# A change to a kernel

A Trainium2 kernel in raw Bass. Each change is traced through the code before it is run; then its result is given, and at the end why.

## The inputs

The reference program's inputs, by name, type and shape:

~~~text
r_x: float32 [1024, 2048]
ids: int32 [1024, 4]
tbl_0: float32 [1000, 4]
tbl_1: float32 [1000000, 4]
tbl_2: float32 [1000, 4]
tbl_3: float32 [1000000, 4]
W_top1: float32 [2560, 512]
b_top1: float32 [512]
W_top2: float32 [512, 256]
b_top2: float32 [256]
W_top3: float32 [256, 1]
L0_rec_er_W1: float32 [2048, 2048]
L0_rec_er_b1: float32 [2048]
L0_rec_er_g1: float32 [2048]
L0_rec_er_be1: float32 [2048]
L0_rec_er_W2: float32 [2048, 2048]
L0_rec_er_b2: float32 [2048]
L0_rec_ei_W1: float32 [2048, 2048]
L0_rec_ei_b1: float32 [2048]
L0_rec_ei_g1: float32 [2048]
L0_rec_ei_be1: float32 [2048]
L0_rec_ei_W2: float32 [2048, 2048]
L0_rec_ei_b2: float32 [2048]
L0_rec_Wq_r: float32 [512, 512]
L0_rec_bq_r: float32 [512]
L0_rec_Wq_i: float32 [512, 512]
L0_rec_bq_i: float32 [512]
L0_rec_Wk_r: float32 [512, 512]
L0_rec_bk_r: float32 [512]
L0_rec_Wk_i: float32 [512, 512]
L0_rec_bk_i: float32 [512]
L0_rec_Wv_r: float32 [512, 512]
L0_rec_bv_r: float32 [512]
L0_rec_Wv_i: float32 [512, 512]
L0_rec_bv_i: float32 [512]
L0_rec_Wo_r: float32 [512, 512]
L0_rec_bo_r: float32 [512]
L0_rec_Wo_i: float32 [512, 512]
L0_rec_bo_i: float32 [512]
L0_rec_int_Wr: float32 [4, 512, 512]
L0_rec_int_Wi: float32 [4, 512, 512]
L0_rec_meas_Mr: float32 [512, 512]
L0_rec_meas_Mi: float32 [512, 512]
L0_rec_post_W: float32 [512, 512]
L0_rec_post_b: float32 [512]
L0_rec_post_g: float32 [512]
L0_rec_post_be: float32 [512]
~~~

## The kernel

This version passes the check below. Parts that the changes do not touch are left out, as marked.

~~~python
from contextlib import ExitStack
import concourse.bass as bass
from concourse import mybir
F32 = mybir.dt.float32
F32R = mybir.dt.float32r
BF16 = mybir.dt.bfloat16
I32 = mybir.dt.int32
U32 = mybir.dt.uint32
ACT = mybir.ActivationFunctionType
ALU = mybir.AluOpType
AX_X = mybir.AxisListType.X
P = 128
B = 1024
IN = 2048
D = 512
NT = 4
H = 8
HD = D // H
BANK = 512
KT = IN // P
DK = D // P
GROUP = 4
CB = 128
CHUNKS = B // CB
TOK = CB * NT
# ... lines 26 to 30 left out
    def sb(self, name, shape, dt=F32):
        return self.ctx.enter_context(self.nc.sbuf_tensor(self.prefix + name, shape, dt))
    def psum(self, name, shape):
        return self.ctx.enter_context(self.nc.psum_tensor(self.prefix + name, shape, F32))
    def sem(self, name):
        return self.ctx.enter_context(self.nc.semaphore(self.prefix + name))
def encoders(nc, io, scratch, keep):
    W1_GROUPS, TOP, GROUPS = 8, 8, 17
    RING = 4
    SLOTS = 4
    EARLY = RING - 1
    HALF = B // 2
    with ExitStack() as ctx:
# ... lines 44 to 48 left out
        w_hi = m.sb("w_hi", [P, RING, D], F32R)
        w_lo = m.sb("w_lo", [P, RING, D], F32R)
# ... lines 51 to 53 left out
        bias = m.sb("bias", [P, GROUPS * GROUP])
# ... lines 55 to 66 left out
        bank_free = m.sem("bank_free")
# ... lines 68 to 73 left out
        squared = m.sem("squared")
        summed = m.sem("summed")
        stored = m.sem("stored")
# ... lines 77 to 106 left out
        def _(pool):
# ... lines 108 to 112 left out
            nc.gpsimd.affine_select(out=keep["ident"][:, :], in_=keep["ident"][:, :],
                                    compare_op=ALU.not_equal, fill=1.0, base=0,
                                    pattern=[[-1, P]], channel_multiplier=1).then_inc(pool_set, 1)
# ... lines 116 to 147 left out
        def _(act):
# ... lines 149 to 159 left out
            def evacuate(g, with_stats):
                act.activation(group_bias[:, :], bias[:, bass.ds(g * GROUP, GROUP)], ACT.Copy).then_inc(bias_set, 1)
                act.wait_ge(bias_set, g + 1)
                for b in range(8):
                    act.wait_ge(bank_ready, 8 * g + b + 1)
                    if with_stats:
                        if not isinstance(g, int) or b >= 2:
                            act.wait_ge(summed, 16 * g + 2 * b - 3)
                        act.activation(square[:, b % 2, :], acc[:, b, :], ACT.Square,
                                       bias=group_bias[:, b // 2:b // 2 + 1]).then_inc(squared, 1)
                    if not isinstance(g, int) or g > 0:
                        act.wait_ge(stored, 128 * g)
                    act.activation(out_stage[:, b, :], acc[:, b, :], ACT.Identity,
                                   bias=group_bias[:, b // 2:b // 2 + 1]).then_inc(bank_free, 1)
            def make_h(e, k):
                act.wait_ge(norm_done, KT * e + k + 1)
                act.activation(src_stage[:, k % SLOTS, :], src_stage[:, k % SLOTS, :], ACT.Gelu,
                               scale=ln_g[:, e * KT + k:e * KT + k + 1],
                               bias=ln_b[:, e * KT + k:e * KT + k + 1]).then_inc(gelu_done, 1)
# ... lines 179 to 228 left out
        def _(dve):
# ... lines 230 to 237 left out
            def add_stats(g, e):
                for b in range(8):
# ... lines 240 to 245 left out
                    dve.wait_ge(bank_free, 8 + 8 * g + b + 1)
                    if not isinstance(g, int) or b >= 2:
                        dve.wait_ge(summed, 16 * g + 2 * b - 2)
                    dve.tensor_tensor(stats[:, e, 0, half], stats[:, e, 0, half], out_stage[:, b, :],
                                      ALU.add).then_inc(summed, 1)
            def normalise(e, k):
                dve.wait_ge(src_in[k % SLOTS], 16 * (KT // SLOTS * (e + 1) + k // SLOTS + 1))
                dve.tensor_tensor(src_stage[:, k % SLOTS, :], src_stage[:, k % SLOTS, :], stats[:, e, 0, :],
                                  ALU.subtract).then_inc(centred, 1)
                dve.wait_ge(centred, KT * e + k + 1)
                dve.tensor_tensor(src_stage[:, k % SLOTS, :], src_stage[:, k % SLOTS, :], stats[:, e, 1, :],
                                  ALU.mult).then_inc(norm_done, 1)
# ... lines 258 to 265 left out
            for e in range(2):
                with dve.Fori(max(4 * e, 1), 4 * e + 4) as g:
# ... lines 268 to 272 left out
            for e in range(2):
                both = lambda i: acc[:, 4 * e + 2 * i:4 * e + 2 * i + 2, :].rearrange("p h n -> p (h n)")
                dve.wait_ge(stats_mm, 4 * e + 4)
                dve.tensor_copy(stats[:, e, 0, :], both(0)).then_inc(stats_dve, 1)
                dve.wait_ge(stats_dve, 4 * e + 1)
                dve.tensor_tensor(src_stage[:, e, :], stats[:, e, 0, :], stats[:, e, 0, :],
                                  ALU.mult).then_inc(stats_dve, 1)
                dve.wait_ge(stats_dve, 4 * e + 2)
                dve.tensor_tensor(stats[:, e, 1, :], both(1), src_stage[:, e, :],
                                  ALU.subtract).then_inc(stats_dve, 1)
                dve.wait_ge(stats_dve, 4 * e + 3)
                dve.tensor_scalar(stats[:, e, 1, :], stats[:, e, 1, :], 0.0, LN_EPS, ALU.max,
                                  ALU.add).then_inc(stats_dve, 1)
# ... lines 286 to 289 left out
            for e in range(2):
# ... lines 291 to 306 left out
                with dve.Fori(g + 1, g + 4) as g:
# ... lines 308 to 314 left out
        def _(pe):
            def gemm(g, source):
                for k in range(KT):
                    if not isinstance(g, int):
# ... lines 319 to 322 left out
                    for mt in range(GROUP):
                        hi = w_hi[:, k % RING, mt * P:(mt + 1) * P]
                        lo = w_lo[:, k % RING, mt * P:(mt + 1) * P]
                        for h in range(2):
                            if k == 0:
                                pe.wait_ge(bank_free, 8 * g + 2 * mt + h + 1)
                            cols = slice(h * HALF, (h + 1) * HALF)
                            pe.matmul(acc[:, 2 * mt + h, :], hi, src_hi[:, k, cols], start=k == 0, stop=False)
                            pe.matmul(acc[:, 2 * mt + h, :], hi, src_lo[:, k, cols], start=False, stop=False)
                        for h in range(2):
                            cols = slice(h * HALF, (h + 1) * HALF)
                            last = pe.matmul(acc[:, 2 * mt + h, :], lo, src_hi[:, k, cols],
                                             start=False, stop=k == KT - 1)
                            if k == KT - 1:
                                last.then_inc(bank_ready, 1)
                    if k < KT - 1:
                        last.then_inc(w_used, 1)
            with pe.Fori(0, W1_GROUPS) as g:
                gemm(g, 0)
            pe.wait_ge(summed, 16 * W1_GROUPS)
            pe.wait_ge(bank_free, 8 * W1_GROUPS + 8)
# ... lines 344 to 348 left out
                                  stats[:, e, i, h * HALF:(h + 1) * HALF], start=True, stop=True
                                  ).then_inc(stats_mm, 1)
            pe.wait_ge(stats_dve, 7)
            gemm(TOP, 0)
            with pe.Fori(TOP + 1, TOP + 5) as g:
                gemm(g, 1)
            with pe.Fori(TOP + 5, GROUPS) as g:
                gemm(g, 2)
# ... lines 357 to 363 stand in the diff
        stage = m.sb("stage", [P, 4, D])
        w_hi = m.sb("w_hi", [P, 6, DK, D], F32R)
# ... lines 366 to 385 stand in the diff
        tile_in = [m.sem(f"tile_in{i}") for i in range(4)]
# ... lines 387 to 396 stand in the diff
        shifted = m.sem("shifted")
        exp_done = m.sem("exp_done")
# ... lines 399 to 409 stand in the diff
        def w_place(t):
            return t + DK if t < DK else t + 2 * DK
        def s_place(c, t):
# ... lines 413 to 418 stand in the diff
            sp.sem_inc(stored[1], 16)
            sp.dma_start(qk_bias[:, :, :], io["b_qk"]).then_inc(w_bias_in, 16)
            sp.dma_start(v_bias[:, :], io["b_v"]).then_inc(w_bias_in, 16)
            def load_w(t):
                sp.wait_ge(split_done, w_place(t) - 3)
                sp.dma_start(stage[:, t % 4, :], io["w_qkv"][t]).then_inc(tile_in[t % 4], 16)
            def load(c, tiles):
                for t in tiles:
                    e, kt = t // DK, t % DK
                    if s_place(c, t) is None:
                        sp.wait_ge(split_done, W_TILES + 8 * c + t - 3)
                    elif s_place(c, t) >= 4:
                        sp.wait_ge(split_done, s_place(c, t) - 3)
                    src = s_src[9 + 4 * e:13 + 4 * e, kt, :, bass.ds(c * CB, CB)].rearrange("n p b -> p n b")
# ... lines 433 to 439 stand in the diff
                load_w(t)
            load(0, range(DK, 2 * DK))
            for t in range(DK, W_TILES):
                load_w(t)
            with sp.Fori(0, CHUNKS - 1) as c:
                load(c + 1, range(0, 6))
                store(c, 0)
                load(c + 1, range(6, 8))
                for blk in range(1, BLK):
                    store(c, blk)
            for blk in range(BLK):
                store(CHUNKS - 1, blk)
            for i in range(2):
# ... lines 453 to 481 stand in the diff
            def split_s(c, t):
                if s_place(c, t) is None:
# ... lines 484 to 522 stand in the diff
                    for t in range(4 * DK, W_TILES):
                        split_w(t)
# ... lines 525 to 548 stand in the diff
                split_w(t)
            for t in range(DK, 2 * DK):
                split_s(0, t)
            for t in range(DK, 4 * DK):
                split_w(t)
            chunk(0, False)
            with act.Fori(1, CHUNKS - 1) as c:
                chunk(c, False)
# ... lines 557 to 567 stand in the diff
                                  w_hi[:, t // DK, t % DK, :].bitcast(F32), ALU.subtract).then_inc(split_done, 1)
            def split_s(c, t):
                if s_place(c, t) is None:
# ... lines 571 to 616 stand in the diff
                wide_total = total[:, :].unsqueeze(2).broadcast_to([P, H * BLK, NT])
                evacuate(c, 0)
                if s_place(c, 0) is not None:
                    for t in range(4 * DK, W_TILES):
                        split_w(t)
# ... lines 622 to 654 stand in the diff
                split_w(t)
            for t in range(DK, 2 * DK):
# ... lines 657 to 676 stand in the diff
                            pe.wait_ge(split_done, W_TILES + 8 * c + DK * e + kt + 1)
                        elif mt == 0:
                            pe.wait_ge(split_done, w_place(DK * j + kt) + 1)
                        hi = w_hi[:, j, kt, mt * P:(mt + 1) * P]
                        lo = w_lo[:, j, kt, mt * P:(mt + 1) * P]
                        pe.matmul(ps[:, j, :], hi, s_hi[:, e, kt, :], start=kt == 0, stop=False)
# ... lines 683 to 739 stand in the diff
                project(c, 0)
# ... lines 741 to 760 stand in the diff
        w_hi = m.sb("w_hi", [P, 2, DK, D], F32R)
        w_lo = m.sb("w_lo", [P, 2, DK, D], F32R)
        x_hi = m.sb("x_hi", [P, 2, DK, TOK], F32R)
        x_lo = m.sb("x_lo", [P, 2, DK, TOK], F32R)
        out_st = m.sb("out_st", [P, 2, NT, DK, CB])
        int_stage = m.sb("int_stage", [P, 2, 2, D])
        bias = m.sb("bias", [P, 2, DK])
        ps = m.psum("ps", [P, 8, BANK])
# ... lines 769 to 772 left out
        split_done = m.sem("split_done")
        ready = m.sem("ready")
        free = m.sem("free")
        stored = [m.sem(f"stored{i}") for i in range(2)]
# ... lines 777 to 780 left out
        src, dst = scratch["mixed"], scratch["attn"]
        w_stage = lambda r: out_st[:, r, :, :, :].rearrange("p n k b -> p n (k b)")
        def place(c, r):
            return 2 * (r + 1) if isinstance(c, int) and c == 0 else 2 * c + r + 3
        @block.sync
        def _(sp):
            sp.dma_start(bias[:, :, :], io["b_o"]).then_inc(bias_in, 16)
            def load(c):
                for r in range(2):
                    if isinstance(c, int) and c == 0:
                        sp.dma_start(w_stage(r), io["w_o"][r]).then_inc(w_in[r], 16)
                    else:
                        sp.wait_ge(split_done, 2 * c + r + 1)
                    for odd in range(2):
                        for blk in range(NT):
                            sp.dma_start(stage[odd * HD:(odd + 1) * HD, r, :, blk * P:(blk + 1) * P],
                                         src[c, blk, r * HD:(r + 1) * HD, odd::2, :]).then_inc(tile_in[r], 16)
            def store(c):
                for r in range(2):
                    sp.wait_ge(free, 8 * c + 4 * r + 12)
                    sp.dma_start(dst[c, r].rearrange("n p x -> p n x"),
                                 out_st[:, r, :, :, :].rearrange("p n k b -> p n (k b)")).then_inc(stored[r], 16)
            sp.sem_inc(stored[0], 16)
            sp.sem_inc(stored[1], 16)
            load(0)
            with sp.Fori(0, AHEAD) as c:
# ... lines 807 to 815 left out
            for r in range(2):
                sp.wait_ge(stored[r], 16 * (CHUNKS + 1))
        @block.scalar
        def _(act):
            act.sem_inc(free, 8)
            act.wait_ge(bias_in, 16)
            def split_x(c, r):
                act.wait_ge(tile_in[r], 128 * (c + 1))
                act.activation(x_hi[:, r, :, :], stage[:, r, :, :], ACT.Identity).then_inc(hi_done, 1)
            def evacuate(c, r):
# ... lines 826 to 833 stand in the diff
                act.activation(w_hi[:, r, :, :], w_stage(r), ACT.Identity).then_inc(hi_done, 1)
                split_x(0, r)
            with act.Fori(0, CHUNKS - 1) as c:
                for r in range(2):
                    evacuate(c, r)
                    split_x(c + 1, r)
            for r in range(2):
                evacuate(CHUNKS - 1, r)
        @block.vector
        def _(dve):
            def split_x(c, r):
                dve.wait_ge(hi_done, place(c, r))
                dve.tensor_tensor(x_lo[:, r, :, :], stage[:, r, :, :], x_hi[:, r, :, :].bitcast(F32),
                                  ALU.subtract).then_inc(split_done, 1)
            def split_int(c, i):
                tile = (slice(None), bass.ds(2 * c + i, 1), slice(None), slice(None))
                staged = int_stage[:, i:i + 1, :, :]
                dve.wait_ge(int_in[i], 16 * c + 16)
                dve.tensor_scalar(int_w["hi"][tile], staged, 1.0, None, ALU.mult).then_inc(int_hi, 1)
                dve.wait_ge(int_hi, 2 * c + i + 1)
                dve.tensor_tensor(int_w["lo"][tile], staged, int_w["hi"][tile].bitcast(F32),
                                  ALU.subtract).then_inc(int_split, 1)
            dve.sem_inc(int_split, 2)
            for r in range(2):
                dve.wait_ge(hi_done, place(0, r) - 1)
                dve.tensor_tensor(w_lo[:, r, :, :], w_stage(r), w_hi[:, r, :, :].bitcast(F32),
                                  ALU.subtract).then_inc(split_done, 1)
# ... lines 861 to 863 left out
            with dve.Fori(1, AHEAD) as c:
# ... lines 865 to 871 left out
        def _(pe):
            def chunk(c):
                for r in range(2):
                    pe.wait_ge(split_done, place(c, r))
                    for mt in range(DK):
                        pe.wait_ge(free, 8 * c + 4 * r + mt + 1)
                        for kt in range(DK):
                            hi = w_hi[:, r, kt, mt * P:(mt + 1) * P]
                            lo = w_lo[:, r, kt, mt * P:(mt + 1) * P]
                            pe.matmul(ps[:, 4 * r + mt, :], hi, x_hi[:, r, kt, :], start=kt == 0, stop=False)
                            pe.matmul(ps[:, 4 * r + mt, :], hi, x_lo[:, r, kt, :], start=False, stop=False)
                            last = pe.matmul(ps[:, 4 * r + mt, :], lo, x_hi[:, r, kt, :], start=False,
                                             stop=kt == DK - 1)
                        last.then_inc(ready, 1)
            chunk(0)
            with pe.Fori(1, CHUNKS) as c:
                chunk(c)
def interference(nc, io, scratch, keep, int_w):
    RE, IM, NEG = range(3)
# ... lines 891 to 896 left out
    with ExitStack() as ctx:
        m = Mem(nc, ctx, "int_")
        stage = m.sb("stage", [P, 2, 2, D])
# ... lines 900 to 910 left out
        ps = m.psum("ps", [P, 8, BANK])
        slot = lambda p: sup if p % 2 else prod
# ... lines 913 to 916 left out
        HALF, HC = B // 2, CHUNKS // 2
# ... lines 918 to 952 left out
        stored = m.sem("stored")
# ... lines 954 to 956 left out
        turned = m.sem("turned")
# ... lines 958 to 1037 left out
                nc.gpsimd.tensor_tensor(m_of("lo", t), stage[:, t % 2, :, :], m_of("hi", t).bitcast(F32),
                                        ALU.subtract).then_inc(meas_split, 1)
# ... lines 1040 to 1087 left out
        def _(act):
            act.sem_inc(free, NT)
            def split_attn(c, n):
# ... lines 1091 to 1097 left out
                act.activation(a_lo[:, n % 2, NEG, :], a_lo[:, n % 2, IM, :].bitcast(F32), ACT.Identity,
                               scale=-1.0).then_inc(neg_done, 1)
# ... lines 1100 to 1119 left out
            def negate():
                act.wait_ge(x_hi_done, 2)
                act.activation(x_of("hi", NEG), x_of("hi", IM).bitcast(F32), ACT.Identity,
                               scale=-1.0).then_inc(x_hi_done, 1)
                act.wait_ge(x_split, 2)
                act.activation(x_of("lo", NEG), x_of("lo", IM).bitcast(F32), ACT.Identity,
                               scale=-1.0).then_inc(x_neg, 1)
# ... lines 1127 to 1133 left out
            def begin_weights(c, p):
                act.wait_ge(cosine, N_PAIRS * c + p + 1)
                for a, b, first in terms(p):
                    if first:
                        act.wait_ge(units, NT * c + b + 1)
                        act.activation(inv[:, b, :], slot(p)[:, 0, :], ACT.Identity, scale=s_now[:, a, b:b + 1],
                                       bias=s_now[:, b, b:b + 1]).then_inc(begun, 1)
# ... lines 1141 to 1200 left out
        def _(dve):
# ... lines 1202 to 1243 left out
            def apply(c, first, tokens, k):
                some = slice(first, first + tokens)
# ... lines 1246 to 1266 left out
                        dve.tensor_tensor(x_of("lo", part), ps[:, 4 * part:4 * part + 4, :],
                                          x_of("hi", part).bitcast(F32), ALU.subtract).then_inc(x_split, 1)
# ... lines 1269 to 1305 left out
        def _(pe):
# ... lines 1307 to 1311 left out
            with pe.Fori(0, CHUNKS) as c:
                for n in range(NT):
# ... lines 1314 to 1318 left out
                    for kt in range(DK):
                        cols = slice(kt * CB, (kt + 1) * CB)
# ... lines 1321 to 1356 left out
def head(nc, io, scratch, keep):
    HALF = B // 2
    HC = HALF // CB
    RE, IM, NEG = range(3)
# ... lines 1361 to 1366 left out
        w_hi = m.sb("w_hi", [P, W_TILES, D], F32R)
        w_lo = m.sb("w_lo", [P, W_TILES, D], F32R)
# ... lines 1369 to 1381 left out
        bias = m.sb("bias", [P, 5, DK])
        mean_w = m.sb("mean_w", [P, P])
        ps = m.psum("ps", [P, 8, BANK])
# ... lines 1385 to 1392 left out
        turned = m.sem("turned")
# ... lines 1394 to 1418 left out
        stored = m.sem("stored")
# ... lines 1420 to 1634 left out
            def turn(part):
                for kt in range(DK):
                    for c in range(HC):
                        last = pe.transpose(ps[:, 4 * part + kt, c * P:(c + 1) * P],
                                            sup[:, c, part, kt * P:(kt + 1) * P], keep["ident"][:, :])
                last.then_inc(turned, 1)
# ... lines 1641 to 1705 left out
def build(nc, io):
    scratch = {
        "pre": nc.dram_tensor("pre", (17, GROUP, P, B), F32).ap(),
        "mixed": nc.dram_tensor("mixed", (CHUNKS, NT, P, H, P), F32).ap(),
        "attn": nc.dram_tensor("attn", (CHUNKS, 2, NT, P, DK * CB), F32).ap(),
        "amp": nc.dram_tensor("amp", (DK, P, B // 2), F32).ap(),
        "sup": nc.dram_tensor("sup", (CHUNKS, P, 2, D), F32).ap(),
# ... lines 1713 to 1715 left out
        keep = {
            "ident": m.sb("ident", [P, P]),
            "ids": m.sb("ids", [P, CHUNKS, NT], I32),
            "strength": m.sb("strength", [P, CHUNKS * NT * NT]),
        }
# ... lines 1721 to 1770 left out
~~~

## The check

Each version is built for the chip and then run in the instruction-level simulator with its race detector on. The run must end, and the outputs must be finite and agree with the reference within bounds. A version can fail by a data race, a semaphore race, a deadlock, NaN or inf, wrong values, a read of memory that it has not written, or a refusal by the build. The simulator fills memory that was never written with NaN and refuses most reads of bytes that still belong to an earlier tile.

## Change 1, to the kernel above

~~~diff
--- before.py
+++ after.py
@@ -357,7 +357,8 @@
 def attention(nc, io, scratch, keep):
     QR, QI, KR, KI, VR, VI = range(6)
     BLK = TOK // P
-    SB = P // NT
+    QUAD = 32
+    QB = QUAD // NT
     W_TILES = 6 * DK
     with ExitStack() as ctx:
         m = Mem(nc, ctx, "att_")
@@ -366,20 +367,19 @@
         w_lo = m.sb("w_lo", [P, 6, DK, D], F32R)
         s_hi = m.sb("s_hi", [P, 2, DK, TOK], F32R)
         s_lo = m.sb("s_lo", [P, 2, DK, TOK], F32R)
-        q1 = m.sb("q1", [P, 2, 2, TOK])
-        q2 = m.sb("q2", [P, 2, 2, TOK])
-        kk = m.sb("kk", [P, 2, 2, TOK])
+        q = m.sb("q", [P, 2, 2, TOK])
+        kk = m.sb("kk", [P, 2, 2, 2, TOK])
         val = m.sb("val", [P, BLK, H, 2, HD])
-        sq_r = m.sb("sq_r", [P, 2 * BLK, P])
-        sq_i = m.sb("sq_i", [P, 2 * BLK, P])
-        mask = m.sb("mask", [P, SB, NT])
+        sq = m.sb("sq", [P, 2, 2 * BLK, 2, QUAD])
+        mask = m.sb("mask", [P, QB])
         prob = m.sb("prob", [P, H, BLK, NT])
         peak = m.sb("peak", [P, H * BLK])
         total = m.sb("total", [P, H * BLK])
-        wide = m.sb("wide", [P, H, P])
-        wide_t = m.sb("wide_t", [P, H, P])
+        wide = m.sb("wide", [P, H * BLK, QUAD])
+        wide_t = m.sb("wide_t", [P, H, BLK, P])
         out_st = m.sb("out_st", [P, 2, H, P])
         qk_bias = m.sb("qk_bias", [P, 4, DK])
+        neg_bias = m.sb("neg_bias", [P, DK])
         v_bias = m.sb("v_bias", [P, H])
         ps = m.psum("ps", [P, 8, BANK])
         w_bias_in = m.sem("w_bias_in")
@@ -387,10 +387,9 @@
         hi_done = m.sem("hi_done")
         split_done = m.sem("split_done")
         gemm_ready = m.sem("gemm_ready")
-        even_free = m.sem("even_free")
-        odd_free = m.sem("odd_free")
+        bank_free = [m.sem(f"bank_free{i}") for i in range(4)]
         scores_done = m.sem("scores_done")
-        score_free = m.sem("score_free")
+        squared = m.sem("squared")
         extracted = m.sem("extracted")
         chain = m.sem("chain")
         root_done = m.sem("root_done")
@@ -399,11 +398,13 @@
         prob_ready = m.sem("prob_ready")
         wide_ready = m.sem("wide_ready")
         turned = m.sem("turned")
-        turned_out = m.sem("turned_out")
         mixed = m.sem("mixed")
         mixed_out = m.sem("mixed_out")
         stored = [m.sem(f"stored{i}") for i in range(2)]
         mask_set = m.sem("mask_set")
+        wide_t_set = m.sem("wide_t_set")
+        neg_set = m.sem("neg_set")
+        val_ready = m.sem("val_ready")
         block = ctx.enter_context(nc.Block())
         s_src = scratch["pre"]
         out = scratch["mixed"]
@@ -413,6 +414,12 @@
             if isinstance(c, int) and c == 0:
                 return t if t < DK else t + DK
             return None
+        def first(c):
+            return isinstance(c, int) and c == 0
+        def in_tokens(t):
+            return t.rearrange("p (n g b) -> p g n b", n=NT, b=QB)
+        def tokens(t):
+            return t.rearrange("p (g n b) -> p g n b", n=NT, b=QB)
         @block.sync
         def _(sp):
             sp.sem_inc(stored[0], 16)
@@ -433,7 +440,7 @@
                     sp.dma_start(stage[:, t % 4, :].rearrange("p (n b) -> p n b", n=NT),
                                  src).then_inc(tile_in[t % 4], 16)
             def store(c, blk):
-                sp.wait_ge(mixed_out, BLK * c + blk + 2)
+                sp.wait_ge(mixed_out, BLK * c + blk + 1)
                 sp.dma_start(out[c, blk], out_st[:, blk % 2, :, :]).then_inc(stored[blk % 2], 16)
             load(0, range(DK))
             for t in range(DK):
@@ -453,29 +460,13 @@
                 sp.wait_ge(stored[i], 16 * (1 + CHUNKS * BLK // 2))
         @block.gpsimd
         def _(pool):
-            pool.sem_inc(wide_ready, 1)
-            nc.gpsimd.memset(mask[:, :, :], 1.0).then_inc(mask_set, 1)
-            pool.wait_ge(mask_set, 1)
-            nc.gpsimd.affine_select(out=mask[:, :, :], in_=mask[:, :, :], compare_op=ALU.is_ge, fill=0.0,
-                                    base=0, pattern=[[-NT, SB], [0, NT]], channel_multiplier=1).then_inc(mask_set, 1)
-            pool.wait_ge(mask_set, 2)
-            nc.gpsimd.affine_select(out=mask[:, :, :], in_=mask[:, :, :], compare_op=ALU.is_ge, fill=0.0,
-                                    base=NT - 1, pattern=[[NT, SB], [0, NT]], channel_multiplier=-1
-                                    ).then_inc(mask_set, 1)
-            pool.wait_ge(mask_set, 3)
-            with pool.Fori(0, CHUNKS) as c:
-                for blk in range(BLK):
-                    pool.wait_ge(prob_ready, c + 1)
-                    pool.wait_ge(turned, BLK * c + blk + 1)
-                    nc.gpsimd.tensor_tensor(
-                        wide[:, :, :].rearrange("p h (b n) -> p h b n", n=NT),
-                        prob[:, :, blk, :].unsqueeze(2).broadcast_to([P, H, SB, NT]),
-                        mask[:, :, :].unsqueeze(1).broadcast_to([P, H, SB, NT]), ALU.mult).then_inc(wide_ready, 1)
+            nc.gpsimd.memset(wide_t[:, :, :, :], 0.0).then_inc(wide_t_set, 1)
         @block.scalar
         def _(act):
-            act.sem_inc(odd_free, 2)
-            act.sem_inc(turned_out, 1)
+            act.sem_inc(bank_free[QI], 1)
+            act.sem_inc(bank_free[KI], 1)
             act.wait_ge(w_bias_in, 32)
+            act.activation(neg_bias[:, :], qk_bias[:, KI, :], ACT.Identity, scale=-1.0).then_inc(neg_set, 1)
             def split_w(t):
                 act.wait_ge(tile_in[t % 4], 16 * (w_place(t) // 4 + 1))
                 act.activation(w_hi[:, t // DK, t % DK, :], stage[:, t % 4, :], ACT.Identity).then_inc(hi_done, 1)
@@ -484,39 +475,39 @@
                     act.wait_ge(tile_in[t % 4], 16 * (W_TILES // 4 + 2 * c + t // 4 + 1))
                 else:
                     act.wait_ge(tile_in[t % 4], 16 * (s_place(c, t) // 4 + 1))
-                act.activation(s_hi[:, t // DK, t % DK, :].rearrange("p (b n) -> p b n", n=NT),
-                               stage[:, t % 4, :].rearrange("p (n b) -> p b n", n=NT),
+                act.activation(tokens(s_hi[:, t // DK, t % DK, :]), in_tokens(stage[:, t % 4, :]),
                                ACT.Identity).then_inc(hi_done, 1)
             def evacuate(c, mt):
-                act.wait_ge(gemm_ready, 24 * c + 4 * mt + 2)
-                act.wait_ge(scores_done, 4 * c + mt + 1)
+                act.wait_ge(gemm_ready, 24 * c + 4 * mt + QI + 1)
+                if not first(c) or mt >= 2:
+                    act.wait_ge(scores_done, 4 * c + mt - 1)
                 slot = mt % 2
                 for h in range(2):
                     rows = slice(h * HD, (h + 1) * HD)
-                    b = qk_bias[rows, QI, mt:mt + 1]
-                    act.activation(q1[HD:P, slot, h, :], ps[rows, QI, :], ACT.Identity, bias=b)
+                    last = act.activation(q[HD:P, slot, h, :], ps[rows, QI, :], ACT.Identity,
+                                          bias=qk_bias[rows, QI, mt:mt + 1])
+                last.then_inc(bank_free[QI], 1)
+                act.wait_ge(gemm_ready, 24 * c + 4 * mt + KI + 1)
                 for h in range(2):
                     rows = slice(h * HD, (h + 1) * HD)
-                    b = qk_bias[rows, QI, mt:mt + 1]
-                    last = act.activation(q2[0:HD, slot, h, :], ps[rows, QI, :], ACT.Identity, bias=b)
-                last.then_inc(odd_free, 1)
-                act.wait_ge(gemm_ready, 24 * c + 4 * mt + 4)
+                    act.activation(kk[HD:P, slot, h, 0, :], ps[rows, KI, :], ACT.Identity,
+                                   bias=qk_bias[rows, KI, mt:mt + 1])
                 for h in range(2):
                     rows = slice(h * HD, (h + 1) * HD)
-                    last = act.activation(kk[HD:P, slot, h, :], ps[rows, KI, :], ACT.Identity,
-                                          bias=qk_bias[rows, KI, mt:mt + 1])
-                last.then_inc(odd_free, 1)
+                    last = act.activation(kk[0:HD, slot, h, 1, :], ps[rows, KI, :], ACT.Identity, scale=-1.0,
+                                          bias=neg_bias[rows, mt:mt + 1])
+                last.then_inc(bank_free[KI], 1)
             def square(c, mt):
-                act.wait_ge(scores_done, 4 * c + mt + 3)
-                act.wait_ge(extracted, 4 * c + mt + 1)
-                act.activation(sq_r[:, :, :], ps[:, 4:6, :].rearrange("p a (k n) -> p (a k) n", k=BLK), ACT.Square)
-                act.activation(sq_i[:, :, :], ps[:, 6:8, :].rearrange("p a (k n) -> p (a k) n", k=BLK),
-                               ACT.Square).then_inc(score_free, 1)
-            def evacuate_v(c, blk):
-                act.wait_ge(gemm_ready, 24 * c + 16 + 2 * blk + 2)
-                act.activation(val[:, blk, :, 1, :],
-                               ps[:, (2 * blk + 1) % 4, :].rearrange("p (h d) -> p h d", h=H),
-                               ACT.Copy).then_inc(odd_free, 1)
+                act.wait_ge(scores_done, 4 * c + mt + 1)
+                if not first(c) or mt >= 2:
+                    act.wait_ge(extracted, 4 * c + mt - 1)
+                act.activation(sq[:, mt % 2, :, :, :].rearrange("p x r t -> p (x r t)"), ps[:, 4 + mt, :],
+                               ACT.Square).then_inc(squared, 1)
+            def evacuate_v(c, v):
+                act.wait_ge(gemm_ready, 24 * c + 16 + v + 1)
+                act.activation(val[:, v % BLK, :, v // BLK, :], ps[:, v % 4, :].rearrange("p (h d) -> p h d", h=H),
+                               ACT.Copy).then_inc(bank_free[v % 4], 1)
+                act.sem_inc(val_ready, 1)
             def chunk(c, last_chunk):
                 evacuate(c, 0)
                 if s_place(c, 0) is not None:
@@ -525,24 +516,24 @@
                 for mt in range(1, 4):
                     evacuate(c, mt)
                     square(c, mt - 1)
-                act.wait_ge(mixed, BLK * c + 1)
                 evacuate_v(c, 0)
+                evacuate_v(c, 1)
                 square(c, 3)
                 act.wait_ge(shifted, 2 * c + 1)
                 act.activation(prob[:, :, :, :], prob[:, :, :, :], ACT.Sqrt).then_inc(root_done, 1)
-                evacuate_v(c, 1)
+                evacuate_v(c, 2)
                 act.wait_ge(shifted, 2 * c + 2)
                 act.activation(prob[:, :, :, :], prob[:, :, :, :], ACT.Exp, scale=HD ** -0.5).then_inc(exp_done, 1)
-                evacuate_v(c, 2)
                 evacuate_v(c, 3)
-                for blk in range(BLK):
-                    act.wait_ge(turned, BLK * c + blk + 2)
-                    act.wait_ge(mixed, BLK * c + blk + 1)
-                    act.activation(wide_t[:, :, :], ps[:, 4:6, :].rearrange("p a (h n) -> p (a h) n", n=P),
-                                   ACT.Copy).then_inc(turned_out, 1)
-                    if not last_chunk:
-                        for t in range(2 * blk, 2 * blk + 2):
-                            split_s(c + 1, t)
+                if not last_chunk:
+                    for t in range(DK):
+                        split_s(c + 1, t)
+                for v in range(BLK, 2 * BLK):
+                    evacuate_v(c, v)
+                if not last_chunk:
+                    for t in range(DK, 2 * DK):
+                        split_s(c + 1, t)
+            act.wait_ge(neg_set, 1)
             for t in range(DK):
                 split_s(0, t)
             for t in range(DK):
@@ -557,11 +548,11 @@
             chunk(CHUNKS - 1, True)
         @block.vector
         def _(dve):
-            dve.sem_inc(even_free, 2)
-            dve.sem_inc(extracted, 1)
-            dve.sem_inc(mixed_out, 1)
+            dve.sem_inc(bank_free[QR], 1)
+            dve.sem_inc(bank_free[KR], 1)
+            dve.tensor_reduce(mask[:, :], keep["ident"][:, :].rearrange("p (g b) -> p b g", b=QB), AX_X,
+                              ALU.add).then_inc(mask_set, 1)
             dve.wait_ge(w_bias_in, 32)
-            dve.wait_ge(mask_set, 3)
             def split_w(t):
                 dve.wait_ge(hi_done, w_place(t) + 1)
                 dve.tensor_tensor(w_lo[:, t // DK, t % DK, :], stage[:, t % 4, :],
@@ -571,46 +562,46 @@
                     dve.wait_ge(hi_done, W_TILES + 8 * c + t + 1)
                 else:
                     dve.wait_ge(hi_done, s_place(c, t) + 1)
-                dve.tensor_tensor(s_lo[:, t // DK, t % DK, :].rearrange("p (b n) -> p b n", n=NT),
-                                  stage[:, t % 4, :].rearrange("p (n b) -> p b n", n=NT),
-                                  s_hi[:, t // DK, t % DK, :].bitcast(F32).rearrange("p (b n) -> p b n", n=NT),
-                                  ALU.subtract).then_inc(split_done, 1)
+                dve.tensor_tensor(tokens(s_lo[:, t // DK, t % DK, :]), in_tokens(stage[:, t % 4, :]),
+                                  tokens(s_hi[:, t // DK, t % DK, :].bitcast(F32)), ALU.subtract).then_inc(split_done, 1)
             def evacuate(c, mt):
-                dve.wait_ge(gemm_ready, 24 * c + 4 * mt + 1)
-                dve.wait_ge(scores_done, 4 * c + mt + 1)
+                dve.wait_ge(gemm_ready, 24 * c + 4 * mt + QR + 1)
+                if not first(c) or mt >= 2:
+                    dve.wait_ge(scores_done, 4 * c + mt - 1)
                 slot = mt % 2
                 for h in range(2):
                     rows = slice(h * HD, (h + 1) * HD)
-                    dve.tensor_scalar(q1[0:HD, slot, h, :], ps[rows, QR, :], qk_bias[rows, QR, mt:mt + 1],
+                    last = dve.tensor_scalar(q[0:HD, slot, h, :], ps[rows, QR, :], qk_bias[rows, QR, mt:mt + 1],
+                                             None, ALU.add)
+                last.then_inc(bank_free[QR], 1)
+                dve.wait_ge(gemm_ready, 24 * c + 4 * mt + KR + 1)
+                for h in range(2):
+                    rows = slice(h * HD, (h + 1) * HD)
+                    dve.tensor_scalar(kk[0:HD, slot, h, 0, :], ps[rows, KR, :], qk_bias[rows, KR, mt:mt + 1],
                                       None, ALU.add)
                 for h in range(2):
                     rows = slice(h * HD, (h + 1) * HD)
-                    last = dve.tensor_scalar(q2[HD:P, slot, h, :], ps[rows, QR, :], qk_bias[rows, QR, mt:mt + 1],
-                                             -1.0, ALU.add, ALU.mult)
-                last.then_inc(even_free, 1)
-                dve.wait_ge(gemm_ready, 24 * c + 4 * mt + 3)
-                for h in range(2):
-                    rows = slice(h * HD, (h + 1) * HD)
-                    last = dve.tensor_scalar(kk[0:HD, slot, h, :], ps[rows, KR, :], qk_bias[rows, KR, mt:mt + 1],
+                    last = dve.tensor_scalar(kk[HD:P, slot, h, 1, :], ps[rows, KR, :], qk_bias[rows, KR, mt:mt + 1],
                                              None, ALU.add)
-                last.then_inc(even_free, 1)
+                last.then_inc(bank_free[KR], 1)
             def extract(c, mt):
-                dve.wait_ge(score_free, 4 * c + mt + 1)
-                dve.tensor_tensor(sq_r[:, :, :], sq_r[:, :, :], sq_i[:, :, :], ALU.add).then_inc(chain, 1)
+                both = sq[:, mt % 2, :, :, :]
+                real = both[:, :, 0, :].rearrange("p x (n b) -> p x n b", b=QB)
+                dve.wait_ge(squared, 4 * c + mt + 1)
+                dve.tensor_tensor(both[:, :, 0, :], both[:, :, 0, :], both[:, :, 1, :], ALU.add).then_inc(chain, 1)
                 dve.wait_ge(chain, 11 * c + 2 * mt + 1)
-                dve.tensor_tensor(sq_r[:, :, :], sq_r[:, :, :],
-                                  mask[:, :, :].rearrange("p b n -> p (b n)").unsqueeze(1).broadcast_to(
-                                      [P, 2 * BLK, P]), ALU.mult).then_inc(chain, 1)
+                dve.tensor_tensor(real, real, mask[:, :].unsqueeze(1).unsqueeze(1).broadcast_to(
+                    [P, 2 * BLK, NT, QB]), ALU.mult).then_inc(chain, 1)
                 dve.wait_ge(chain, 11 * c + 2 * mt + 2)
-                if mt == 0:
-                    dve.wait_ge(wide_ready, BLK * c + 1)
-                dve.tensor_reduce(prob[:, 2 * mt:2 * mt + 2, :, :].rearrange("p h k n -> p (h k) n"),
-                                  sq_r[:, :, :].rearrange("p x (b n) -> p x n b", n=NT),
+                dve.tensor_reduce(prob[:, 2 * mt:2 * mt + 2, :, :].rearrange("p h k n -> p (h k) n"), real,
                                   AX_X, ALU.add).then_inc(extracted, 1)
-            def evacuate_v(c, blk):
-                dve.wait_ge(gemm_ready, 24 * c + 16 + 2 * blk + 1)
-                dve.tensor_copy(val[:, blk, :, 0, :],
-                                ps[:, (2 * blk) % 4, :].rearrange("p (h d) -> p h d", h=H)).then_inc(even_free, 1)
+            def out_blk(c, blk):
+                dve.wait_ge(mixed, BLK * c + blk + 1)
+                dve.wait_ge(stored[blk % 2], 16 * (2 * c + blk // 2 + 1))
+                pair = 4 + 2 * (blk % 2)
+                dve.tensor_tensor(out_st[:, blk % 2, :, :],
+                                  ps[:, pair:pair + 2, :].rearrange("p a (h n) -> p (a h) n", n=P),
+                                  v_bias[:, :].unsqueeze(2).broadcast_to([P, H, P]), ALU.add).then_inc(mixed_out, 1)
             def chunk(c, last_chunk):
                 flat = prob[:, :, :, :].rearrange("p h k n -> p (h k) n")
                 wide_peak = peak[:, :].unsqueeze(2).broadcast_to([P, H * BLK, NT])
@@ -622,33 +613,36 @@
                 for mt in range(1, 4):
                     evacuate(c, mt)
                     extract(c, mt - 1)
-                dve.wait_ge(mixed, BLK * c + 1)
-                evacuate_v(c, 0)
                 extract(c, 3)
-                dve.wait_ge(extracted, 4 * c + 5)
+                dve.wait_ge(extracted, 4 * c + 4)
                 dve.tensor_scalar(flat, flat, EPS, None, ALU.add).then_inc(shifted, 1)
-                evacuate_v(c, 1)
                 dve.wait_ge(root_done, c + 1)
                 dve.tensor_reduce(peak[:, :], flat, AX_X, ALU.max).then_inc(chain, 1)
                 dve.wait_ge(chain, 11 * c + 9)
                 dve.tensor_tensor(flat, flat, wide_peak, ALU.subtract).then_inc(shifted, 1)
-                evacuate_v(c, 2)
                 dve.wait_ge(exp_done, c + 1)
                 dve.tensor_reduce(total[:, :], flat, AX_X, ALU.add).then_inc(chain, 1)
                 dve.wait_ge(chain, 11 * c + 10)
                 dve.reciprocal(total[:, :], total[:, :]).then_inc(chain, 1)
                 dve.wait_ge(chain, 11 * c + 11)
                 dve.tensor_tensor(flat, flat, wide_total, ALU.mult).then_inc(prob_ready, 1)
-                evacuate_v(c, 3)
+                dve.wait_ge(prob_ready, c + 1)
+                dve.tensor_tensor(wide[:, :, :].rearrange("p x (n b) -> p x n b", b=QB),
+                                  flat.unsqueeze(3).broadcast_to([P, H * BLK, NT, QB]),
+                                  mask[:, :].unsqueeze(1).unsqueeze(1).broadcast_to([P, H * BLK, NT, QB]),
+                                  ALU.mult).then_inc(wide_ready, 1)
+                dve.wait_ge(wide_ready, c + 1)
+                if not first(c):
+                    dve.wait_ge(mixed, BLK * c)
+                for j in range(P // QUAD):
+                    rows = slice(j * QUAD, (j + 1) * QUAD)
+                    dve.transpose(wide_t[rows, :, :, rows].rearrange("p h k t -> p (h k) t"),
+                                  wide[rows, :, :]).then_inc(turned, 1)
                 for blk in range(BLK):
                     if not last_chunk:
                         for t in range(2 * blk, 2 * blk + 2):
                             split_s(c + 1, t)
-                    dve.wait_ge(mixed, BLK * c + blk + 2)
-                    dve.wait_ge(stored[blk % 2], 16 * (2 * c + blk // 2 + 1))
-                    dve.tensor_tensor(out_st[:, blk % 2, :, :], ps[:, 6:8, :].rearrange("p a (h n) -> p (a h) n", n=P),
-                                      v_bias[:, :].unsqueeze(2).broadcast_to([P, H, P]),
-                                      ALU.add).then_inc(mixed_out, 1)
+                    out_blk(c, blk)
             for t in range(DK):
                 split_s(0, t)
             for t in range(DK):
@@ -657,20 +651,17 @@
                 split_s(0, t)
             for t in range(DK, 4 * DK):
                 split_w(t)
+            dve.wait_ge(mask_set, 1)
+            dve.wait_ge(wide_t_set, 1)
             chunk(0, False)
             with dve.Fori(1, CHUNKS - 1) as c:
                 chunk(c, False)
             chunk(CHUNKS - 1, True)
         @block.tensor
         def _(pe):
-            pe.sem_inc(scores_done, 2)
-            pe.sem_inc(turned, 1)
-            pe.sem_inc(mixed, 1)
-            def bank_wait(c, i):
-                pe.wait_ge(odd_free if i % 2 else even_free, 12 * c + i // 2 + 1)
             def project(c, mt):
                 for j in (QR, QI, KR, KI):
-                    bank_wait(c, 4 * mt + j)
+                    pe.wait_ge(bank_free[j], 6 * c + mt + 1)
                     e = j % 2
                     for kt in range(DK):
                         if mt == 0 and s_place(c, 0) is None:
@@ -683,57 +674,47 @@
                         pe.matmul(ps[:, j, :], hi, s_lo[:, e, kt, :], start=False, stop=False)
                         last = pe.matmul(ps[:, j, :], lo, s_hi[:, e, kt, :], start=False, stop=kt == DK - 1)
                     last.then_inc(gemm_ready, 1)
-            def values(c, blk):
-                for e in range(2):
-                    i = 2 * blk + e
-                    bank_wait(c, 16 + i)
+            def values(c, vs):
+                for v in vs:
+                    blk, e = v % BLK, v // BLK
+                    pe.wait_ge(bank_free[v % 4], 6 * c + 4 + v // 4 + 1)
                     cols = slice(blk * P, (blk + 1) * P)
                     for kt in range(DK):
-                        if blk == 0 and s_place(c, 0) is not None:
+                        if v % BLK == 0 and s_place(c, 0) is not None:
                             pe.wait_ge(split_done, w_place(DK * (VR + e) + kt) + 1)
                         hi, lo = s_hi[:, e, kt, cols], s_lo[:, e, kt, cols]
-                        pe.matmul(ps[:, i % 4, :], hi, w_hi[:, VR + e, kt, :], start=kt == 0, stop=False)
-                        pe.matmul(ps[:, i % 4, :], hi, w_lo[:, VR + e, kt, :], start=False, stop=False)
-                        last = pe.matmul(ps[:, i % 4, :], lo, w_hi[:, VR + e, kt, :], start=False,
+                        pe.matmul(ps[:, v % 4, :], hi, w_hi[:, VR + e, kt, :], start=kt == 0, stop=False)
+                        pe.matmul(ps[:, v % 4, :], hi, w_lo[:, VR + e, kt, :], start=False, stop=False)
+                        last = pe.matmul(ps[:, v % 4, :], lo, w_hi[:, VR + e, kt, :], start=False,
                                          stop=kt == DK - 1)
                     last.then_inc(gemm_ready, 1)
             def scores(c, mt):
-                pe.wait_ge(even_free, 12 * c + 2 * mt + 4)
-                pe.wait_ge(odd_free, 12 * c + 2 * mt + 4)
-                if mt == 0:
-                    pe.wait_ge(turned_out, BLK * c + 1)
-                    pe.wait_ge(mixed_out, BLK * c + 1)
-                else:
-                    pe.wait_ge(score_free, 4 * c + mt)
+                pe.wait_ge(bank_free[KR], 6 * c + mt + 2)
+                pe.wait_ge(bank_free[KI], 6 * c + mt + 2)
+                if mt == 0 and not first(c):
+                    pe.wait_ge(mixed_out, BLK * c)
                 slot = mt % 2
                 for h in range(2):
                     for blk in range(BLK):
-                        cols = slice(blk * P, (blk + 1) * P)
-                        pe.matmul(ps[:, 4 + h, cols], q1[:, slot, h, cols], kk[:, slot, h, cols],
-                                  start=True, stop=True)
-                        last = pe.matmul(ps[:, 6 + h, cols], q2[:, slot, h, cols], kk[:, slot, h, cols],
-                                         start=True, stop=True)
+                        place = (h * BLK + blk) * 2 * QUAD
+                        for j in range(P // QUAD):
+                            some = slice(blk * P + j * QUAD, blk * P + (j + 1) * QUAD)
+                            last = pe.matmul(
+                                ps[j * QUAD:(j + 1) * QUAD, 4 + mt, place:place + 2 * QUAD].rearrange(
+                                    "p (r t) -> p r t", r=2),
+                                q[:, slot, h, some], kk[:, slot, h, :, some], start=True, stop=True)
                 last.then_inc(scores_done, 1)
-            def turn(c, blk):
-                pe.wait_ge(wide_ready, BLK * c + blk + 2)
+            def mix(c, blk):
                 if blk == 0:
-                    pe.wait_ge(score_free, 4 * c + 4)
-                else:
-                    pe.wait_ge(turned_out, BLK * c + blk + 1)
+                    pe.wait_ge(turned, 4 * c + 4)
+                    pe.wait_ge(squared, 4 * c + 4)
+                elif blk >= 2:
+                    pe.wait_ge(mixed_out, BLK * c + blk - 1)
+                pe.wait_ge(val_ready, 8 * c + BLK + blk + 1)
+                pair = 4 + 2 * (blk % 2)
                 for h in range(H):
-                    last = pe.transpose(ps[:, 4 + h // 4, (h % 4) * P:(h % 4 + 1) * P], wide[:, h, :],
-                                        keep["ident"][:, :])
-                last.then_inc(turned, 1)
-            def mix(c, blk):
-                pe.wait_ge(turned_out, BLK * c + blk + 2)
-                if blk == 0:
-                    pe.wait_ge(even_free, 12 * c + 14)
-                    pe.wait_ge(odd_free, 12 * c + 14)
-                else:
-                    pe.wait_ge(mixed_out, BLK * c + blk + 1)
-                for h in range(H):
-                    last = pe.matmul(ps[:, 6 + h // 4, (h % 4) * P:(h % 4 + 1) * P],
-                                     val[:, blk, h, :, :].rearrange("p r d -> p (r d)"), wide_t[:, h, :],
+                    last = pe.matmul(ps[:, pair + h // 4, (h % 4) * P:(h % 4 + 1) * P],
+                                     val[:, blk, h, :, :].rearrange("p r d -> p (r d)"), wide_t[:, h, blk, :],
                                      start=True, stop=True)
                 last.then_inc(mixed, 1)
             def chunk(c):
@@ -741,20 +722,17 @@
                 for mt in range(1, 4):
                     project(c, mt)
                     scores(c, mt - 1)
-                values(c, 0)
+                values(c, range(0, 2))
                 scores(c, 3)
-                for blk in range(1, BLK):
-                    values(c, blk)
-                turn(c, 0)
-                for blk in range(1, BLK):
-                    turn(c, blk)
-                    mix(c, blk - 1)
-                mix(c, BLK - 1)
+                values(c, range(2, 2 * BLK))
+                for blk in range(BLK):
+                    mix(c, blk)
             chunk(0)
             with pe.Fori(1, CHUNKS) as c:
                 chunk(c)
 def out_proj(nc, io, scratch, keep, int_w):
     AHEAD = 6
+    QB = 32 // NT
     with ExitStack() as ctx:
         m = Mem(nc, ctx, "out_")
         stage = m.sb("stage", [P, 2, DK, TOK])
@@ -826,8 +804,8 @@
                 act.wait_ge(stored[r], 16 * (c + 1))
                 for mt in range(DK):
                     act.wait_ge(ready, 8 * c + 4 * r + mt + 1)
-                    act.activation(out_st[:, r, :, mt, :],
-                                   ps[:, 4 * r + mt, :].rearrange("p (b n) -> p n b", n=NT),
+                    act.activation(out_st[:, r, :, mt, :].rearrange("p n (g b) -> p n g b", b=QB),
+                                   ps[:, 4 * r + mt, :].rearrange("p (g n b) -> p n g b", n=NT, b=QB),
                                    ACT.Identity, bias=bias[:, r, mt:mt + 1]).then_inc(free, 1)
             for r in range(2):
                 act.wait_ge(w_in[r], 16)
~~~

### Trace

1. Hunks in order.
 - Constants: `QUAD = 32`, `QB = 8`.
 - Buffers: `q`, `kk`, `sq`, `mask`, `wide`, `wide_t` and `neg_bias` replace `q1`, `q2`, `sq_r`, `sq_i` and the old shapes.
 - Semaphores: `bank_free[4]`, `squared`, `wide_t_set`, `neg_set` and `val_ready` come in. `even_free`, `odd_free`, `score_free` and `turned_out` go.
 - Helpers: `first`, `in_tokens`, `tokens`.
 - SP: `store` waits for one less.
 - Pool: only a memset of `wide_t`.
 - ACT: negated bias, new `evacuate`, `square` into `sq`, and all eight value evacuations.
 - DVE: mask by reduce, `extract`, `wide`, four transposes, `out_blk`.
 - PE: 32-column score tiles in banks 4 to 7, reordered values, no PE transpose, `mix` on bank pairs.
 - `out_proj`: the output is read in (g n b) order.

2. Token order. `tokens` gives index 32g + 8n + b, with g from 0 to 15. A 128-token block holds four quadrants, each with 8 batches and 4 tokens. `out_proj` reads `"p (g n b) -> p n g b"` with `b=QB` = 8, which is the same order. The mask is the sum over g of `ident[p, 8g+b]`, hence 1 where p mod 8 = b. For p = 37, b = 5. The order agrees.

3. Does the score arithmetic hold? `q` is [QR; QI]. `kk` index 0 is [KR; KI] and index 1 is [-KI; KR]. The products are QR·KR + QI·KI and QI·KR - QR·KI, the old real and imaginary parts. `neg_bias` is written with `scale=-1.0`, and `act.wait_ge(neg_set, 1)` stands before its first reader. Values agree.

4. Score placement. `place = (h * BLK + blk) * 64` runs 0, 64, ..., 448, each tile 64 columns wide, so the bank is filled to 512. Outputs start at partitions 0, 32, 64 and 96, legal column tiles. Each has `start=True, stop=True`; clearing bits in the bank and quadrant harms nothing, since no group accumulates over several matmuls. `square` then reads only written PSUM.

5. Semaphores for `sq`. `square(0,2)` waits for `extracted` >= 1, so extract 0 has released slot 0. `square(c,0)` for c = 1 waits for 3, which is extract 2, the last user of slot 0. `extract` waits for `squared` >= 4c+mt+1. Its three operations are chained at 11c+2mt+1 and +2; eight such increments per chunk plus three more give 11. The counts hold.

6. Bank counts. `bank_free[j]` starts at 1, gains four from the projections and two from the values: six per chunk. For c = 0, v = 0 waits for 5 and v = 4 waits for 6. For c = 1, mt = 0 waits for 7. DVE and ACT both raise banks 0 and 2, but each evacuation waits for a `gemm_ready` that follows PE's wait on the previous one, so the increments are ordered. `scores(c,3)` waits for 6c+5 on KR and KI before values 2 and 3 are issued, and is met.

7. Transpose. `wide[rows, :, :]` is [32, 32, 32], and the output view merges h (step 512) and k (step 128) into 32 blocks. Each is a 32×32 block, which suits the DVE transpose. Off-diagonal zeros come from the Pool memset, ordered by `dve.wait_ge(wide_t_set, 1)` and then `turned`. In later chunks `dve.wait_ge(mixed, BLK * c)` holds the overwrite until all mixes have read it. `mix(c,0)` waits for `turned` >= 4c+4, all four pieces.

8. Mix banks. Block 0 uses 4 and 5, block 1 uses 6 and 7, both after `squared` >= 4c+4. Block 2 waits for `mixed_out` >= 4c+1, and block 3 for 4c+2. The next chunk's `scores` waits for 4(c+1). No collision appears.

9. Deadlock? ACT splits t = 0..3 after value 3 (`gemm_ready` 24c+20), when `s_hi[:, 0]` is no longer read; t = 4..7 follow value 7. SP can load tiles 4 and 5 once tiles 0 and 1 are split, and DVE splits these before `out_blk(c,0)`. `store(c,0)` waits for `mixed_out` 4c+1, and then tiles 6 and 7 load. No cycle is found.

10. What orders `val` before `mix`? ACT issues `act.activation(val...).then_inc(bank_free[v % 4], 1)` and then a separate `act.sem_inc(val_ready, 1)`. PE waits only for `val_ready` >= 8c+5 at block 0, meaning values 0 to 4. The Trainium skill's PSUM page says a sequencer-only semaphore operation waits for earlier instructions to be dispatched, not completed. The last relevant `bank_free` wait of PE is 6c+6, which covers values 0 to 3 only. `turned` comes from DVE, whose last dependence on ACT there is `exp_done`, issued before value 4. Nothing orders value 4's write of `val[:, 0, :, 1, :]` against `mix(c,0)`. This is a race if the program is built.

11. Space: is there room for the larger `wide_t`? Per partition, in bytes:
 - `stage` 8192
 - `w_hi` and `w_lo` 2 × 49152 = 98304, running 106496
 - `s_hi` and `s_lo` 32768, running 139264
 - `q` 8192, running 147456
 - `kk` 16384, running 163840
 - `val` 16384, running 180224
 - `sq` 4096, running 184320
 - `wide` 4096, running 188416
 - `wide_t` 8·4·128·4 = 16384, running 204800
 - `out_st` 8192, running 212992
 
 Small ones: `prob` 512, `peak` and `total` 256, `mask` 32, `qk_bias` 64, `neg_bias` 16, `v_bias` 32, making 912, hence 213904. `keep` stays alive: `ident` 512, `ids` 128, `strength` 512, hence 215056.

12. The limit. The Trainium skill's SBUF page gives 224 KiB active less 16 KiB of descriptor scratch: 229376 - 16384 = 212992 bytes. The total is 2064 over, and the large buffers alone already fill it exactly. The former version had `sq_r` and `sq_i` at 8192 and `wide_t` at 4096, so its large buffers came to 204800 and its total was near 207 thousand, which fits. All these tensors enter one `ExitStack` beside the outer `keep`, so none is released early. The remaining doubt is whether the reserve applies in full to this build, whose options are not printed.

13. Weighing. Two faults stand. The allocation exceeds the usable partition by 2064 bytes, and that is met at build, before anything runs. If the reserve were smaller, the unordered `val_ready` increment would be flagged as a data race on `val`. Arithmetic, bank counts and the transpose hold. The forecast is a refusal for lack of SBUF space, with the race as the second candidate.

Verdict before the run: the build refuses it (chance of passing: 6 in 100).

### Result

The version was refused by the build.

~~~text
AssertionError: ran out of SBUF while allocating tensor att_out_st (dt.float32[128, 2, 8, 128]); need 8192B, have 6080B (base=223264, top=229344)
  line 1746, in kernel: build(nc, io)
  line 1700, in build: attention(nc, io, scratch, keep)
  line 380, in attention: out_st = m.sb("out_st", [P, 2, H, P])
  line 32, in sb: return self.ctx.enter_context(self.nc.sbuf_tensor(self.prefix + name, shape, dt))
~~~

## Trying a fix

Steps 11 and 12 found this: `att_out_st` needs 8192 B and 6080 B remain, 2112 short, with the biases still to come. `wide` (4096 B) can share `sq`, dead after extract 3. Step 10's uncounted completion, `val_ready`, is mended too, using `bank_free`.

~~~diff
--- before.py
+++ after.py
@@ -376,5 +376,5 @@
         peak = m.sb("peak", [P, H * BLK])
         total = m.sb("total", [P, H * BLK])
-        wide = m.sb("wide", [P, H * BLK, QUAD])
+        wide = sq[:, :, :, :, :].rearrange("p s x r t -> p (s x r) t")
         wide_t = m.sb("wide_t", [P, H, BLK, P])
         out_st = m.sb("out_st", [P, 2, H, P])
@@ -405,5 +405,4 @@
         wide_t_set = m.sem("wide_t_set")
         neg_set = m.sem("neg_set")
-        val_ready = m.sem("val_ready")
         block = ctx.enter_context(nc.Block())
         s_src = scratch["pre"]
@@ -508,5 +507,4 @@
                 act.activation(val[:, v % BLK, :, v // BLK, :], ps[:, v % 4, :].rearrange("p (h d) -> p h d", h=H),
                                ACT.Copy).then_inc(bank_free[v % 4], 1)
-                act.sem_inc(val_ready, 1)
             def chunk(c, last_chunk):
                 evacuate(c, 0)
@@ -711,5 +709,5 @@
                 elif blk >= 2:
                     pe.wait_ge(mixed_out, BLK * c + blk - 1)
-                pe.wait_ge(val_ready, 8 * c + BLK + blk + 1)
+                pe.wait_ge(bank_free[blk], 6 * c + 7)
                 pair = 4 + 2 * (blk % 2)
                 for h in range(H):
~~~

Space left before `out_st` becomes 10176 B, enough for it and the biases. The `extracted` wait precedes the write of `wide`; its transposes reach the next `square` through `turned`, PE order and `scores_done`. Count 6c+7 of `bank_free[blk]` covers both values of the block. The remaining risk is a fault the refusal hid: an operand form of the DVE transpose or of the 32-column score matmuls, or an unordered access outside the printed parts. Chance of passing: 77 in 100.

The patched version passed the check.

The run confirms that the patched version fits and passes the check; it was not run on a chip. The patch cures the fault and keeps the change, giving up only separate storage for `wide`; existing waits already order that sharing. No run tested the `bank_free[blk]` hunk alone, so the race is not proven. `q`, 8192 bytes, could have hosted `wide` too: the next `gemm_ready` follows the transposes through PE.

## Why change 1 failed

All tensors live together must fit in one partition; the Trainium skill's SBUF page gives 224 KiB less a 16 KiB reserve. Before the change `wide_t` took 4096 bytes. The change frees 4096 in the squares but adds 12288 in `wide_t`; with `mask` 480 smaller and `neg_bias` 16 larger, the net growth is 7728. The smaller `wide_t` was what kept the earlier version within the space.

On a chip. The build refuses this version, so no program exists and nothing reaches a chip.

The trace in hindsight. The forecast was right, decided by steps 11 and 12. Step 12's "The total is 2064 over", repeated in step 13, is false by the message: with the three bias tensors the version is 2224 over. The other 160 bytes are 128 below the base that no printed line explains and a top of 229344, 32 under 229376. Step 12's "the large buffers alone already fill it exactly" is false too: against that top less 16384 they are 32 over. Step 11 counted only the printed outer tensors; the left-out lines of `build` may hold more. The result settles step 12's doubt over the reserve only as likely: the base fits it within 128 bytes.

Step 10's second fault, the separate `act.sem_inc(val_ready, 1)`, was never run, since the build stopped first. The patched version lacks it: `mix` waits for `bank_free[blk]` at 6c+7, which the activation of value blk+4 raises itself (1 + 4 projections + 2 values per chunk).

To carry over. When a change enlarges or reshapes SBUF buffers in a nearly full kernel, add up bytes per partition for every tensor live together, outer ones included, against 224 KiB less the 16 KiB reserve. When scratch is then aliased, follow the waits from the last access of each use to the first write of the next, in both directions and across loop turns.
